# A change to a kernel

A Trainium2 kernel in raw Bass. Each change is traced through the code before it is run; then its result is given, and at the end why.

## The inputs

From the reference program:

~~~python
kernel_name = 'mk_sandwich_d1_jaxref_r4_e6cff5'
~~~

The reference program's inputs, by name, type and shape:

~~~text
L0_attn_x: float32 [8, 2048, 256]
L0_attn_Wk: float32 [256, 256]
L0_attn_Wq: float32 [256, 256]
L0_attn_Wv: float32 [256, 256]
L0_attn_Wo: float32 [256, 256]
L0_attn_bo: float32 [256]
L0_ffn_W_r: float32 [256, 256]
L0_ffn_W_k: float32 [256, 256]
L0_ffn_W_v: float32 [256, 256]
L0_ffn_mu_r: float32 [256]
L0_ffn_mu_k: float32 [256]
~~~

## The kernel

This version passes the check below. Parts that the changes do not touch are left out, as marked.

~~~python
from contextlib import ExitStack
import concourse.bass as bass
from concourse import mybir
F32 = mybir.dt.float32
F16 = mybir.dt.float16
ALU = mybir.AluOpType
ACT = mybir.ActivationFunctionType
AX = mybir.AxisListType
P = 128
HALF = P // 2
def sandwich(nc, x, Wk, Wq, Wv, Wo, bo, W_r, W_k, W_v, mu_r, mu_k, out):
    B, L, A = x.shape
    H, HS, M, ITERS = 16, 16, 64, 6
    KB = A // P
    HB = H // KB
    PAIRS, PB = H // 2, H // 2 // KB
    CH = 512
    NC, NT = L // CH, CH // P
    DEN = L // M
    TM = P // DEN
    EPS = 1e-5
    QSCALE = HS ** -0.5
    assert HS * HB == P and M == HALF and NC == 4 and NT == 4
    ctx = ExitStack()
    with ctx:
        def sb(name, shape, dt=F32, c=ctx):
            return c.enter_context(nc.sbuf_tensor(name, shape, dt))
        def sem(name):
            return ctx.enter_context(nc.semaphore(name))
        bank = [ctx.enter_context(nc.psum_tensor(f"bank{i}", [P, 512], F32)) for i in range(2)]
        wide = [ctx.enter_context(nc.psum_tensor(f"wide{i}", [P, 1024], F32)) for i in range(2)]
        acc = [ctx.enter_context(nc.psum_tensor(f"acc{i}", [P, 512], F32)) for i in range(2)]
        lm_dram = nc.dram_tensor("landmarks", [B, P, 4 * KB * M], F16).ap()
        zt_dram = nc.dram_tensor("inverse", [B, P, PAIRS * M], F32).ap()
        ident = sb("ident", [P, P])
        pool_w = sb("pool_w", [P, 2 * M - TM])
# ... lines 37 to 45 left out
        WS = 16.0
        w16 = sb("w16", [P, 3, 2, KB, A], F16)
# ... lines 48 to 55 left out
        w16_hi = sem("w16_hi")
        w16_lo = sem("w16_lo")
        sel_made = sem("sel_made")
        eyes_made = sem("eyes_made")
# ... lines 60 to 63 left out
        mv1 = [sb(f"mv1{n}", [P, L // P, 2]) for n in range(B)]
        rstd1 = [sb(f"rstd1{n}", [P, L // P]) for n in range(B)]
        part1 = ctx.enter_context(ExitStack())
        GR = 4
        ROWS = range(GR)
        NTL = NC * NT
        wq = sb("wq", [P, KB, A], c=part1)
        wk = sb("wk", [P, KB, A], c=part1)
        wv = sb("wv", [P, KB, A], c=part1)
        wnat = sb("wnat", [P, 3, KB, A], c=part1)
        NX1 = 3
# ... lines 75 to 84 stand in the diff
        qbd = [sb(f"qbd{i}", [P, KB, HB, M], c=part1) for i in range(2)]
        X = [sb(f"X{s}", [P, PAIRS, M], c=part1) for s in ROWS]
        XT = [sb(f"XT{s}", [P, PAIRS, M], c=part1) for s in ROWS]
        mx = [sb(f"mx{s}", [P, PAIRS], c=part1) for s in ROWS]
        rsum1 = [sb(f"rsum1{s}", [P, PAIRS], c=part1) for s in ROWS]
        rcp1 = [sb(f"rcp1{s}", [P, PAIRS], c=part1) for s in ROWS]
        rc1 = [sb(f"rc1{s}", [P, 2, PAIRS], c=part1) for s in ROWS]
        cm = [sb(f"cm{s}", [PAIRS, 2, 2], c=part1) for s in ROWS]
        cg = [sb(f"cg{s}", [PAIRS, 2, 2], c=part1) for s in ROWS]
        gb = [sb(f"gb{s}", [PAIRS, 2, M], c=part1) for s in ROWS]
        gcol = [sb(f"gcol{s}", [P, PAIRS], c=part1) for s in ROWS]
# ... lines 96 to 102 left out
        pb = [[bank[0][:, :], bank[1][:, :]], [wide[0][:, 0:512], wide[0][:, 512:1024]],
              [wide[1][:, 0:512], wide[1][:, 512:1024]], [acc[0][:, :], acc[1][:, :]]]
        p_in = [sem(f"p_in{s}") for s in ROWS]
        p_pooled = sem("p_pooled")
        p_zero = sem("p_zero")
        p_pe = sem("p_pe")
        p_act = sem("p_act")
        p_dve = sem("p_dve")
        lm_out = sem("lm_out")
        zt_out = sem("zt_out")
        pe_steps = ([(n, s) for n in ("lT", "qk", "logits", "XT", "sums", "g") for s in ROWS]
                    + [(n, i, s) for i in range(ITERS) for names in (["S"], ["T2"], ["T3"], ["Z", "ZT"])
                       for s in ROWS for n in names if not (n == "Z" and i == ITERS - 1)])
        act_steps = ([(n, s) for names in (["ln", "rstd"], ["xlT"], ["ql", "kl", "lm"], ["exp"], ["XT", "XThi"],
                                           ["Zhi", "ZThi"])
                      for s in ROWS for n in names]
                     + [(n, i, s) for i in range(ITERS) for names in (["S"], ["ZTbd"], ["T2"], ["T3"], ["Z", "ZT"])
                        for s in ROWS for n in names
# ... lines 121 to 138 stand in the diff
        xin = [sb(f"xin{i}", [P, NT, A], c=part2) for i in range(2)]
        xhat = [sb(f"xhat{i}", [P, NT, A], c=part2) for i in range(2)]
        xT = sb("xT", [P, 2, KB, CH], F16, c=part2)
        qh = sb("qh", [P, KB, L], F16, c=part2)
        ql = sb("ql", [P, KB, L], F16, c=part2)
        kh = sb("kh", [P, KB, CH], F16, c=part2)
        kl = sb("kl", [P, KB, CH], F16, c=part2)
# ... lines 146 to 175 left out
        def hold(eng):
            eng.sem_inc(held[eng.engine], 1)
        class Norm:
# ... lines 179 to 201 left out
            def root(self, act, g, c):
                act.wait_ge(self.rstd_made, g)
                act.wait_ge(self.mv_made, g + 1)
                nc.scalar.activation(self.ln[:, :], self.mv[c % self.copies][:, :, 1], ACT.Ln,
                                     bias=EPS).then_inc(self.ln_made, 1)
                act.wait_ge(self.ln_made, g + 1)
                nc.scalar.activation(self.rstd[c % self.copies][:, :], self.ln[:, :], ACT.Exp,
                                     scale=-0.5).then_inc(self.rstd_made, 1)
# ... lines 210 to 312 left out
        for key in order:
            used[key] = Use(counted)
            counted = tuple(n + u for n, u in zip(counted, USES.get(key[0], (0, 0, 0))))
        class At:
            def __init__(self, b):
                self.b = b
            def __getitem__(self, key):
                return used[key[0], key[1], self.b - (key[2] if len(key) > 2 else 0)]
        def part2_program(eng, stage):
            for name, c, b in order:
                if name in stage:
# ... lines 324 to 329 stand in the diff
                sp.dma_start(wnat[:, w, :, :], src.rearrange("(k p) n -> p k n", p=P)).then_inc(weights_in, 16)
            sp.dma_start(bo_all[:, :], bo.rearrange("(a n) -> a n", a=1).to_broadcast([P, A])).then_inc(weights_in, 16)
            for w, src in enumerate([mu_r, mu_k]):
# ... lines 333 to 344 stand in the diff
                    hold(sp)
                    sp.dma_start(lm_dram[bass.ds(n, 1)].rearrange("a p n -> p (a n)"),
# ... lines 347 to 355 stand in the diff
                    for h in range(HB):
                        q, j = h // 2, h % 2
                        r = slice(32 * slot + HS * j, 32 * slot + HS * (j + 1))
                        sp.dma_start(q_stack[r, q::PB, j * M:(j + 1) * M],
                                     src[h * HS:(h + 1) * HS, t, 0, :, :]).then_inc(q_stack_in, 16)
            def load_bd(dst, lo, key, b, done):
                n = 2 if lo else 1
                src = lm_dram[bass.ds(b, 1)].rearrange("a p (t w k m) -> p (a t) w k m", t=2, w=2, k=KB)
                for h in range(HB):
                    r = slice(h * HS, (h + 1) * HS)
                    for t in range(n):
                        sp.dma_start(dst[r, t, :, h % 2, :], src[r, t, key, :, :]).then_inc(done, 16)
            def stage_X(at, b, c):
                if b > 0 or c >= 2:
                    sp.wait_ge(x_applied, b * NC + c - 1)
                src = x[bass.ds(b, 1), c * CH:(c + 1) * CH, :].rearrange("a (t p) n -> p (a t) n", p=P)
                sp.dma_start(xin[c % 2][:, :, :], src).then_inc(x_in[c % 2], 16)
            def stage_Q(at, b, c):
                if b > 0:
                    for w in range(2):
                        sp.wait_ge(wide_drained[w], at["B2", NC - 1, 1].wide + 1)
                else:
                    sp.wait_ge(bd_cleared, 2)
                load_bd(q_bd, False, 0, b, q_bd_in)
            def stage_K(at, b, c):
                if b > 0:
                    for w in range(2):
                        sp.wait_ge(wide_drained[w], at["C2", NC - 1, 1].wide + 1)
                else:
                    sp.wait_ge(bd_cleared, 2)
                load_bd(kA_bd, False, 1, b, kA_bd_in)
            def stage_S(at, b, c):
                if b > 0:
                    for w in range(2):
                        sp.wait_ge(wide_drained[w], at["FS", 7, 1].wide + 1)
                else:
                    sp.wait_ge(stack_cleared, 1)
                load_q_stack(b)
            def stage_AK(at, b, c):
                for k in range(KB):
                    sp.wait_ge(acc_drained[k], at["AK", c].acc + 1)
                for slot, src in enumerate((kh, kh, kl)):
                    for q in range(PB):
                        sp.dma_start(k_stack[32 * slot:32 * slot + 32, q::PB, c * CH:(c + 1) * CH],
                                     src[32 * q:32 * q + 32, :, :]).then_inc(k_stack_in, 16)
            def stage_Z(at, b, c):
                if b > 0:
                    sp.wait_ge(k_bd_free, b)
                    sp.wait_ge(zt_free, b)
                else:
                    sp.wait_ge(setup2, 3)
                load_bd(kE_bd, True, 1, b, kE_bd_in)
                sp.dma_start(zt[:, :, :].rearrange("p a m -> p (a m)"),
                             zt_dram[bass.ds(b, 1)].rearrange("a p n -> p (a n)")).then_inc(zt_in, 16)
            def stage_E(at, b, c):
                sp.wait_ge(xm_made, b * NC + c)
                hold(sp)
                src = x[bass.ds(b, 1), c * CH:(c + 1) * CH, :].rearrange("a (t p) n -> p (a t) n", p=P)
                sp.dma_start(xres[:, :, :], src).then_inc(res_in[c % 2], 16)
            def stage_GA(at, b, c):
                sp.wait_ge(fin_made, b * NC + c + 1)
                hold(sp)
                dst = out[bass.ds(b, 1), c * CH:(c + 1) * CH, :].rearrange("a (t p) n -> p (a t) n", p=P)
                sp.dma_start(dst, ob[c % 2][:, :, :]).then_inc(fin_out[c % 2], 16)
            part2_program(sp, {"X": stage_X, "Q": stage_Q, "K": stage_K, "S": stage_S, "KC": stage_AK, "Z": stage_Z,
                               "XR": stage_E, "GO": stage_GA})
            for i in range(2):
                sp.wait_ge(fin_out[i], 16 * B * NC // 2)
        @block.gpsimd
        def _(pool):
            g = nc.gpsimd
            g.memset(ident[:, :], 0.0).then_inc(const_made, 1)
            g.memset(pool_w[:, :], 1.0 / DEN).then_inc(const_made, 1)
# ... lines 429 to 434 left out
            g.affine_select(out=pool_w[:, :], in_=pool_w[:, :], compare_op=ALU.is_ge, fill=0.0, base=DEN * o,
                            pattern=[[-DEN, 2 * M - TM]], channel_multiplier=1).then_inc(const_made, 1)
            pool.wait_ge(const_made, 6)
            g.affine_select(out=pool_w[:, :], in_=pool_w[:, :], compare_op=ALU.is_ge, fill=0.0,
                            base=DEN - 1 - DEN * o, pattern=[[DEN, 2 * M - TM]],
# ... lines 440 to 443 left out
            g.affine_select(out=head_mask[:, :], in_=head_mask[:, :], compare_op=ALU.is_ge, fill=0.0,
                            base=HS - 1, pattern=[[HS, HB]], channel_multiplier=-1).then_inc(const_made, 1)
            op = ones_pair[:, :].rearrange("p (h d) -> p h d", h=2)
            g.affine_select(out=op, in_=op, compare_op=ALU.is_ge, fill=0.0, base=0,
                            pattern=[[-M, 2], [0, HS]], channel_multiplier=1).then_inc(const_made, 1)
            pool.wait_ge(const_made, 10)
            g.affine_select(out=op, in_=op, compare_op=ALU.is_ge, fill=0.0, base=M - 1,
# ... lines 451 to 461 stand in the diff
            g.memset(kA_bd[:, :, :, :, :], 0.0).then_inc(bd_cleared, 1)
            g.memset(q_stack[:, :, :], 0.0).then_inc(stack_cleared, 1)
            g.memset(vv[:, :, :, HS:HS + 1], 1.0).then_inc(setup2, 1)
            g.memset(kE_bd[:, :, :, :, :], 0.0).then_inc(setup2, 1)
            g.memset(wbd[:, :, :, :], 0.0).then_inc(setup2, 1)
            pool.wait_ge(bd_cleared, 2)
            pool.wait_ge(stack_cleared, 1)
# ... lines 469 to 480 left out
            def stage_T(at, b, c):
# ... lines 482 to 486 left out
                g.tensor_tensor(xkT[:, :, :], x2T[:, :, 1:CH + 1], x2T[:, :, 0:CH],
                                ALU.subtract).then_inc(dx_made, 1)
# ... lines 489 to 494 left out
        def _(act):
            sc = nc.scalar
            nc.scalar.preload_act_table_set("natural_log_exp_and_others")
            for w, dst in enumerate([wrT, wkT, wvT]):
                act.wait_ge(wT_full, w + 1)
                sc.activation(dst[:, :, :], wide[w % 2][:, 0:KB * A].rearrange("p (k n) -> p k n", k=KB),
                              ACT.Copy).then_inc(wT_drained, 1)
# ... lines 502 to 516 stand in the diff
                    qk = pb[s][0][:, 0:2 * KB * M].rearrange("p (a k m) -> p a k m", a=2, k=KB)
                    sc.activation(qlT[s][:, 0, :, :], qk[:, 0, :, :], ACT.Copy, scale=QSCALE).then_inc(p_act, 1)
                    sc.activation(qlT[s][:, 1, :, :], qk[:, 1, :, :], ACT.Copy).then_inc(p_act, 1)
                    act.wait_ge(p_act, of(act_steps, i, "kl", s))
                    act.wait_ge(lm_out, 16 * GR * i)
                    sc.activation(lm16[s][:, 0:2, :, :], qlT[s][:, :, :, :], ACT.Copy).then_inc(p_act, 1)
                for s in ROWS:
                    act.wait_ge(p_dve, of(dve_steps, i, "shift", s))
                    sc.activation(X[s][:, :, :], X[s][:, :, :], ACT.Exp).then_inc(p_act, 1)
                for s in ROWS:
                    act.wait_ge(p_pe, of(pe_steps, i, "XT", s))
                    sc.activation(XT[s][:, :, :], pm(pb[s][0]), ACT.Copy).then_inc(p_act, 1)
                    act.wait_ge(p_act, of(act_steps, i, "XT", s))
                    sc.activation(ST_d[s][:, :, 0, :], XT[s][:, :, :], ACT.Copy, scale=XS).then_inc(p_act, 1)
                for s in ROWS:
                    act.wait_ge(p_dve, of(dve_steps, i, "gXT", s))
                    sc.activation(Z_d[s][:, :, 0, :], XT[s][:, :, :], ACT.Copy, scale=ZS).then_inc(p_act, 1)
                    sc.activation(ZT_d[s][:, :, 0, :], X[s][:, :, :], ACT.Copy, scale=ZS).then_inc(p_act, 1)
                def high(name, it, s, dst, src, scale):
                    act.wait_ge(p_pe, of(pe_steps, i, name, it, s))
                    sc.activation(dst[s][:, :, 0, :], pm(src), ACT.Copy, scale=scale).then_inc(p_act, 1)
                for it in range(ITERS):
                    for s in ROWS:
                        high("S", it, s, ST_d, pb[s][0], SS / (XS * ZS))
                    if it < ITERS - 1:
                        for s in ROWS:
                            if it == 0:
                                act.wait_ge(p_dve, of(dve_steps, i, "ZTlo", s))
                            else:
                                act.wait_ge(p_dve, of(dve_steps, i, "ZTlo", it - 1, s))
                            act.wait_ge(p_zero, 3 * GR)
                            for j in range(2):
                                r = slice(j * HALF, (j + 1) * HALF)
                                ins = sc.activation(ZT_bd[s][r, :, :, j * M:(j + 1) * M], ZT_d[s][r, :, :, :], ACT.Copy)
                            ins.then_inc(p_act, 1)
                    for s in ROWS:
                        high("T2", it, s, ST_d, pb[s][1], -1.0 / SS)
                    for s in ROWS:
                        high("T3", it, s, ST_d, pb[s][0], 1.0 / SS)
                    if it < ITERS - 1:
# ... lines 557 to 570 stand in the diff
                u = at["R", c].bank
                for k in range(KB):
                    act.wait_ge(bank_full[k], u + 1)
                    sc.activation(xT[:, 0, k, :], bank[k][:, :], ACT.Copy).then_inc(x_hi, 1)
            def stage_AQ(at, b, c):
                u = at["AQ", c].bank
                for k in range(KB):
                    act.wait_ge(bank_full[k], u + 1)
                    sc.activation(qh[:, k, c * CH:(c + 1) * CH], bank[k][:, :], ACT.Copy,
                                  scale=QSCALE / WS).then_inc(q_hi, 1)
            def stage_AK(at, b, c):
                a = at["AK", c].acc
                act.wait_ge(k_stack_in, 16 * NKS * (b * NC + c))
                for k in range(KB):
                    act.wait_ge(acc_full[k], a + 1)
                    sc.activation(kh[:, k, :], acc[k][:, :], ACT.Copy, scale=1.0 / WS).then_inc(k_hi, 1)
            def stage_AV(at, b, c):
                u = at["AV", c].bank
                for j in range(2):
                    act.wait_ge(bank_full[j], u + 1)
                    sc.activation(vv[:, c * NT + 2 * j:c * NT + 2 * j + 2, :, 0:HS],
                                  bank[j][:, :].rearrange("p (t h d) -> p t h d", t=2, h=H), ACT.Copy,
                                  scale=1.0 / WS)\
                        .then_inc(bank_drained[j], 1)
            def stage_FS(at, b, i):
                if i or b:
                    act.wait_ge(acc_full[1], (at["FV", i - 1] if i else at["FV", 7, 1]).acc + 1)
                for w in range(2):
                    act.wait_ge(wide_full[w], at["FS", i].wide + 1)
                    sc.activation(e3[w][:, :], wide[w][:, :], ACT.Exp).then_inc(wide_drained[w], 1)
# ... lines 601 to 608 left out
            def stage_D(at, b, c):
                u = at["D", c]
                for j in range(2):
                    act.wait_ge(bank_full[j], u.bank + 1)
                    sc.activation(m1T[:, j * 256:(j + 1) * 256], bank[j][:, 0:256], ACT.Copy).then_inc(bank_drained[j], 1)
            def scores(at, c, k):
                u = at[f"E{k + 1}", c]
                for w in range(2):
                    j = 2 * k + w
                    act.wait_ge(wide_full[w], u.wide + 1)
                    sc.activation(p1[:, 2 * j:2 * j + 2, :], wide[w][:, :].rearrange("p (a n) -> p a n", a=2),
                                  ACT.Exp).then_inc(wide_drained[w], 1)
# ... lines 621 to 632 left out
            def stage_T(at, b, c):
                u, n = at["T", c].bank, b * NC + c
                act.wait_ge(carry, n + 1)
                for k in range(KB):
                    act.wait_ge(bank_full[k], u + 1)
                    sc.activation(x2T[:, k, 1:CH + 1], bank[k][:, :], ACT.Copy).then_inc(bank_drained[k], 1)
            def stage_GR(at, b, c):
                u, n = at["GR", c].bank, b * NC + c
                act.wait_ge(norm_f.stats_made, n)
                for j in range(2):
                    act.wait_ge(bank_full[j], u + 1)
                    sc.activation(sg[:, 2 * j:2 * j + 2, :], bank[j][:, :].rearrange("p (t n) -> p t n", t=2),
                                  ACT.Exp, scale=-1.0).then_inc(bank_drained[j], 1)
            def stage_GK(at, b, c):
# ... lines 647 to 650 left out
                for k in range(KB):
                    act.wait_ge(acc_full[k], a + 1)
                    sc.activation(ka[:, k, :], acc[k][:, :], ACT.Relu).then_inc(acc_drained[k], 1)
                for k in range(KB):
                    act.wait_ge(acc_drained[k], a + 1)
                sc.activation(ka[:, :, :], ka[:, :, :], ACT.Square).then_inc(ka_made, 1)
            def stage_GB(at, b, c):
# ... lines 658 to 660 left out
                sc.activation(sg[:, :, :], sg[:, :, :], ACT.Ln, bias=1.0).then_inc(sg_ln, 1)
                act.wait_ge(sg_ln, n + 1)
                sc.activation(sg[:, :, :], sg[:, :, :], ACT.Exp, scale=-1.0).then_inc(sg_made, 1)
# ... lines 664 to 673 left out
        def _(dve):
            v = nc.vector
            dve.wait_ge(const_made, NCONST)
            v.tensor_copy(ident16[:, :], ident[:, :]).then_inc(eyes_made, 1)
            for dst, scale in ((eye7, -7.0 * SS), (eye15, 15.0 * SS * SS), (eye13, 13.0 * SS * SS)):
                v.tensor_scalar(dst[:, :], eye[:, :], scale, None, ALU.mult).then_inc(eyes_made, 1)
            dve.wait_ge(eyes_made, 4)
            v.tensor_reduce(sel4[:, :], ident[:, :].rearrange("p (q r) -> p r q", q=PB)[:, 0:2 * KB, :], AX.X,
                            ALU.add).then_inc(sel_made, 1)
            dve.wait_ge(sel_made, 1)
# ... lines 684 to 726 stand in the diff
                    v.tensor_tensor(lm16[s][:, 2:4, :, :], qlT[s][:, :, :, :], lm16[s][:, 0:2, :, :],
                                    ALU.subtract).then_inc(p_dve, 1)
                    if s >= 2:
                        dve.wait_ge(p_pe, of(pe_steps, i, "logits", s - 2))
                    for k in range(KB):
                        ins = v.tensor_tensor(qbd[s % 2][:, k, :, :],
                                              qlT[s][:, 0, k, :].unsqueeze(1).to_broadcast([P, HB, M]),
                                              head_mask[:, :].unsqueeze(2).to_broadcast([P, HB, M]), ALU.mult)
                    ins.then_inc(p_dve, 1)
                for s in ROWS:
                    dve.wait_ge(p_pe, of(pe_steps, i, "logits", s))
                    dve.wait_ge(zt_out, 16 * GR * i)
                    v.tensor_reduce(mx[s][:, :], pm(pb[s][1]), AX.X, ALU.max).then_inc(p_dve, 1)
                    done("max", s)
                    v.tensor_tensor(X[s][:, :, :], pm(pb[s][1]), mx[s][:, :].unsqueeze(2).to_broadcast(full),
                                    ALU.subtract).then_inc(p_dve, 1)
                for s in ROWS:
                    dve.wait_ge(p_act, of(act_steps, i, "exp", s))
                    v.tensor_reduce(rsum1[s][:, :], X[s][:, :, :], AX.X, ALU.add).then_inc(p_dve, 1)
# ... lines 746 to 748 left out
                    v.tensor_tensor(X[s][:, :, :], X[s][:, :, :], rcp1[s][:, :].unsqueeze(2).to_broadcast(full),
                                    ALU.mult).then_inc(p_dve, 1)
                    done("X", s)
                    v.tensor_reduce(rc1[s][:, 0, :], X[s][:, :, :], AX.X, ALU.add).then_inc(p_dve, 1)
                def low(hi_key, dst, src, scale):
                    dve.wait_ge(p_act, of(act_steps, i, *hi_key))
                    v.scalar_tensor_tensor(out=dst[:, :, 1, :], in0=src, scalar=scale, in1=dst[:, :, 0, :],
                                           op0=ALU.mult, op1=ALU.subtract).then_inc(p_dve, 1)
# ... lines 757 to 763 left out
                for s in ROWS:
                    dve.wait_ge(p_act, of(act_steps, i, "XT", s))
                    v.tensor_reduce(rc1[s][:, 1, :], XT[s][:, :, :], AX.X, ALU.add).then_inc(p_dve, 1)
                    low(("XThi", s), ST_d[s], XT[s][:, :, :], XS)
                    blocks(("XTlo", s), XT_bd[s], ST_d[s])
                for s in ROWS:
                    dve.wait_ge(p_pe, of(pe_steps, i, "sums", s))
                    v.tensor_reduce(cm[s][:, :, :], pb[s][1][0:PAIRS, 0:2 * P]
                                    .rearrange("p (a h m) -> p a h m", a=2, h=2), AX.X, ALU.max).then_inc(p_dve, 1)
                    done("cm", s)
                    v.tensor_tensor(cg[s][:, 0, :], cm[s][:, 0, :], cm[s][:, 1, :], ALU.mult).then_inc(p_dve, 1)
                    done("cg", s)
                    v.reciprocal(cg[s][:, 1, :], cg[s][:, 0, :]).then_inc(p_dve, 1)
                    done("cr", s)
                    v.tensor_copy(gb[s][:, :, :], cg[s][:, 1, :].unsqueeze(2).to_broadcast([PAIRS, 2, M]))\
                        .then_inc(p_dve, 1)
                for s in ROWS:
                    dve.wait_ge(p_pe, of(pe_steps, i, "g", s))
                    v.tensor_copy(gcol[s][:, :], pb[s][1][:, 0:PAIRS]).then_inc(p_dve, 1)
                    done("gcol", s)
                    gc = gcol[s][:, :].unsqueeze(2).to_broadcast(full)
                    v.tensor_tensor(X[s][:, :, :], X[s][:, :, :], gc, ALU.mult).then_inc(p_dve, 1)
                    v.tensor_tensor(XT[s][:, :, :], XT[s][:, :, :], gc, ALU.mult).then_inc(p_dve, 1)
# ... lines 787 to 801 stand in the diff
                            low(("ZT", it, s), ZT_d[s], pm(pb[s][0]), 0.25 / SS)
                        else:
# ... lines 804 to 811 stand in the diff
                if b or c >= 2:
                    u = (at["R", c - 2] if c >= 2 else at["R", c + 2, 1]).bank
                    for k in range(KB):
                        dve.wait_ge(bank_full[k], u + 1)
                dve.wait_ge(x_in[c % 2], 16 * (b * 2 + c // 2 + 1))
                for t in range(NT):
                    ins = v.tensor_scalar(xhat[c % 2][:, t, :], xin[c % 2][:, t, :], mv1[b][:, c * NT + t, 0:1],
                                          rstd1[b][:, c * NT + t:c * NT + t + 1], ALU.subtract, ALU.mult)
                ins.then_inc(x_applied, 1)
            def stage_R(at, b, c):
                for k in range(KB):
                    dve.wait_ge(x_hi, (b * NC + c) * KB + k + 1)
                    v.tensor_tensor(xT[:, 1, k, :], bank[k][:, :], xT[:, 0, k, :],
                                    ALU.subtract).then_inc(bank_drained[k], 1)
            def stage_AQ(at, b, c):
                span = slice(c * CH, (c + 1) * CH)
                for k in range(KB):
                    dve.wait_ge(q_hi, (b * NC + c) * KB + k + 1)
                    v.scalar_tensor_tensor(out=ql[:, k, span], in0=bank[k][:, :], scalar=QSCALE / WS, in1=qh[:, k, span],
                                           op0=ALU.mult, op1=ALU.subtract).then_inc(bank_drained[k], 1)
            def stage_AK(at, b, c):
                for k in range(KB):
                    dve.wait_ge(k_hi, (b * NC + c) * KB + k + 1)
                    v.scalar_tensor_tensor(out=kl[:, k, :], in0=acc[k][:, :], scalar=1.0 / WS, in1=kh[:, k, :],
                                           op0=ALU.mult, op1=ALU.subtract).then_inc(acc_drained[k], 1)
# ... lines 837 to 846 left out
            def row_maxima(at, b, c, half):
                u = at[f"B{half + 1}", c]
                for j in (2 * half, 2 * half + 1):
                    dve.wait_ge(wide_full[j % 2], u.wide + 1)
                    v.tensor_reduce(m3[:, 2 * j:2 * j + 2, c], wide[j % 2][:, :].rearrange("p (a n) -> p a n", a=2),
                                    AX.X, ALU.max).then_inc(wide_drained[j % 2], 1)
            def token_maxima(at, b, c, half):
                u = at[f"C{half + 1}", c]
                tiles = slice(c * NT + 2 * half, c * NT + 2 * half + 2)
                for w in range(2):
                    dve.wait_ge(wide_full[w], u.wide + 1)
                    v.tensor_reduce(m1[:, tiles, 2 * w:2 * w + 2, :].rearrange("p t q x -> p q t x"),
                                    wide[w][:, :].rearrange("p (q t x m) -> p q t x m", q=2, t=2, m=M),
                                    AX.X, ALU.max).then_inc(wide_drained[w], 1)
# ... lines 861 to 925 left out
            def stage_G2(at, b, c):
# ... lines 927 to 929 left out
                for j in range(2):
                    dve.wait_ge(bank_full[j], u + 1)
                    v.tensor_tensor(ob[c % 2][:, 2 * j:2 * j + 2, :], bank[j][:, :].rearrange("p (t n) -> p t n", t=2),
                                    sg[:, 2 * j:2 * j + 2, :], ALU.mult).then_inc(bank_drained[j], 1)
# ... lines 934 to 949 left out
        def _(pe):
            mm = nc.tensor.matmul
            tr = nc.tensor.transpose
# ... lines 953 to 963 left out
            def heads(dst, left, right, sem_value=None):
                for a in range(PAIRS):
                    for j in range(2):
                        r = slice(j * HALF, (j + 1) * HALF)
                        ins = mm(dst[r, a * M:(a + 1) * M], left[r, a, :], right(r, a), start=True, stop=True)
                return ins
            pe.wait_ge(eyes_made, 4)
            def product(dst, left, right, added=()):
                for a in range(PAIRS):
                    terms = [(scaled(a), identity) for scaled, identity in added]
                    terms += [(left[:, a, 0, :], right[:, a, 0, :]), (left[:, a, 0, :], right[:, a, 1, :]),
                              (left[:, a, 1, :], right[:, a, 0, :])]
                    for n, (l, r) in enumerate(terms):
                        ins = mm(dst[:, a * M:(a + 1) * M], l, r, start=(n == 0), stop=(n == len(terms) - 1))
                return ins
            for i in range(B // GR):
# ... lines 980 to 993 stand in the diff
                    for a, w in enumerate((wq, wk)):
                        for o in range(KB):
                            for k in range(KB):
                                ins = mm(pb[s][0][:, (a * KB + o) * M:(a * KB + o + 1) * M],
                                         w[:, k, o * P:(o + 1) * P], xlT[s][:, k, :], start=(k == 0), stop=(k == KB - 1))
                    ins.then_inc(p_pe, 1)
                for s in ROWS:
                    pe.wait_ge(p_dve, of(dve_steps, i, "qbd", s))
                    for a in range(PAIRS):
                        k, j = a // PB, a % PB
                        ins = mm(pb[s][1][:, a * M:(a + 1) * M],
                                 qbd[s % 2][:, k, 2 * j:2 * j + 2, :].rearrange("p h m -> p (h m)"), qlT[s][:, 1, k, :],
                                 start=True, stop=True)
                    ins.then_inc(p_pe, 1)
                for s in ROWS:
                    pe.wait_ge(p_dve, of(dve_steps, i, "X", s))
                    hold(pe)
                    heads(pb[s][0], X[s], lambda r, a: ident[r, r]).then_inc(p_pe, 1)
                for s in ROWS:
                    pe.wait_ge(p_dve, of(dve_steps, i, "cs", s))
                    for a in range(2):
                        ins = tr(pb[s][1][0:PAIRS, a * P:(a + 1) * P], rc1[s][:, a, :], ident[:, :])
                    ins.then_inc(p_pe, 1)
                for s in ROWS:
                    pe.wait_ge(p_dve, of(dve_steps, i, "gb", s))
                    mm(pb[s][1][:, 0:PAIRS], gb[s][:, :, :].rearrange("p h m -> p (h m)"), ident[0:PAIRS, 0:PAIRS],
                       start=True, stop=True).then_inc(p_pe, 1)
                for it in range(ITERS):
                    for s in ROWS:
                        key = ("ZTlo", s) if it == 0 else ("ZTlo", it - 1, s)
                        pe.wait_ge(p_dve, of(dve_steps, i, *key))
                        product(pb[s][0], XT_bd[s], Z_d[s]).then_inc(p_pe, 1)
                    for s in ROWS:
                        pe.wait_ge(p_dve, of(dve_steps, i, "Sbd", it, s))
                        product(pb[s][1], ST_bd[s], ST_d[s],
                                [(lambda a: ident16[:, :], eye15[:, :]),
                                 (lambda a: ST_bd[s][:, a, 0, :], eye7[:, :]),
                                 (lambda a: ST_bd[s][:, a, 1, :], eye7[:, :])]).then_inc(p_pe, 1)
                    for s in ROWS:
                        pe.wait_ge(p_dve, of(dve_steps, i, "T2lo", it, s))
                        product(pb[s][0], ST_bd[s], ST_d[s],
                                [(lambda a: ident16[:, :], eye13[:, :])]).then_inc(p_pe, 1)
                    for s in ROWS:
                        pe.wait_ge(p_dve, of(dve_steps, i, "T3bd", it, s))
                        if it < ITERS - 1:
# ... lines 1039 to 1046 stand in the diff
            def stage_R(at, b, c):
                u, n = at["R", c], b * NC + c
                pe.wait_ge(x_applied, n + 1)
                for k in range(KB):
                    pe.wait_ge(bank_drained[k], u.bank)
                    for t in range(NT):
                        ins = tr(bank[k][:, t * P:(t + 1) * P], xhat[c % 2][:, t, k * P:(k + 1) * P], ident[:, :])
                    ins.then_inc(bank_full[k], 1)
            def project(w, dst, drained, n, full, c):
                for o in range(KB):
                    pe.wait_ge(drained[o], n)
                    for i, (k, wt, xt) in enumerate(TERMS):
# ... lines 1059 to 1309 left out
~~~

## The check

Each version is built for the chip and then run in the instruction-level simulator with its race detector on. The run must end, and the outputs must be finite and agree with the reference within bounds. A version can fail by a data race, a semaphore race, a deadlock, NaN or inf, wrong values, a read of memory that it has not written, or a refusal by the build. The simulator fills memory that was never written with NaN and refuses most reads of bytes that still belong to an earlier tile.

## Change 1, to the kernel above

~~~diff
--- before.py
+++ after.py
@@ -75,10 +75,10 @@
         x1in = [sb(f"x1in{i}", [P, NTL, A], c=part1) for i in range(NX1)]
         st1 = [sb(f"st1{s}", [P, NTL, 6], c=part1) for s in ROWS]
         ln1 = [sb(f"ln1{s}", [P, NTL], c=part1) for s in ROWS]
-        pw = [sb(f"pw{i}", [P, NTL * (M + TM)], c=part1) for i in range(2)]
-        stl = [sb(f"stl{s}", [M, 6], c=part1) for s in ROWS]
-        mvl = [sb(f"mvl{s}", [M, 2], c=part1) for s in ROWS]
-        xl = [sb(f"xl{s}", [M, A], c=part1) for s in ROWS]
+        pw = [sb(f"pw{i}", [P, NTL * 32 + 4 * TM], c=part1) for i in range(2)]
+        stl = [sb(f"stl{s}", [P, 6], c=part1) for s in ROWS]
+        mvl = [sb(f"mvl{s}", [P, 2], c=part1) for s in ROWS]
+        xl = [sb(f"xl{s}", [P, A], c=part1) for s in ROWS]
         xlT = [sb(f"xlT{s}", [P, KB, M], c=part1) for s in ROWS]
         qlT = [sb(f"qlT{s}", [P, 2, KB, M], c=part1) for s in ROWS]
         lm16 = [sb(f"lm16{s}", [P, 4, KB, M], F16, c=part1) for s in ROWS]
@@ -121,18 +121,40 @@
                         if not (n in ("Z", "ZT", "ZTbd") and i == ITERS - 1)])
         STATS = ([("st", 0), ("st", 1)] + [k for s in range(2, GR) for k in (("pw", s - 2), ("st", s))]
                  + [("pw", GR - 2), ("pw", GR - 1)])
-        dve_steps = ([(n, s) for name, s in STATS for n in (("st", "mv") if name == "st" else ("pw",))]
-                     + [(n, s) for names in (["stl", "mvl", "xl"], ["lmlo", "qbd"],
-                                           ["max", "shift"], ["sum", "rcp", "X", "rs"], ["cs", "XTlo", "XTbd"],
-                                           ["cm", "cg", "cr", "gb"], ["gcol", "gX", "gXT"], ["Zlo", "ZTlo"])
-                      for s in ROWS for n in names]
-                     + [(n, i, s) for i in range(ITERS)
-                        for names in (["Slo", "Sbd"], ["T2lo"], ["T3lo", "T3bd"], ["Zlo", "ZTlo"])
-                        for s in ROWS for n in names if not (n == "Zlo" and i == ITERS - 1)])
+        FRONT = [(n, s) for names in (["stl", "mvl", "xl"], ["lmlo", "qbd"], ["max", "shift"], ["sum", "rcp", "X", "rs"],
+                                      ["cs", "XTlo", "XTbd"], ["cm", "cg", "cr", "gb"], ["gcol", "gX", "gXT"],
+                                      ["Zlo", "ZTlo"])
+                 for s in ROWS for n in names]
+        PHASES = (["Slo", "Sbd"], ["T2lo"], ["T3lo", "T3bd"], ["Zlo", "ZTlo"])
+        def stat_steps(s):
+            return [("st", s, q) for q in range(NQ)] + [("mv", s)]
+        NQ = 4
+        AHEAD = [[k] for s in range(GR - 1) for k in stat_steps(s)] + [[], [("pw", 0)], [("pw", 1)]]
+        AHEAD += [[] for _ in range(4 * ITERS - len(AHEAD))]
+        STATS = [[k for name, s in STATS for k in (stat_steps(s) if name == "st" else [(name, s)])],
+                 stat_steps(GR - 1) + [("pw", GR - 2), ("pw", GR - 1)]]
+        dve_steps, act_order = [], []
+        for i in range(B // GR):
+            dve_steps += [(i, *k) for k in STATS[i] + FRONT]
+            for it in range(ITERS):
+                for ph, names in enumerate(PHASES):
+                    dve_steps += [(i, n, it, s) for s in ROWS for n in names if not (n == "Zlo" and it == ITERS - 1)]
+                    if i == 0:
+                        dve_steps += [(1, *k) for k in AHEAD[4 * it + ph]]
+        pe_steps = [(i, *k) for i in range(B // GR) for k in pe_steps]
+        roots = [("ln", GR - 1), ("rstd", GR - 1)]
+        for i in range(B // GR):
+            act_order += [(i, *k) for k in act_steps if len(k) == 2 and (k[0] not in ("ln", "rstd") or i == 0 or k in roots)]
+            for it in range(ITERS):
+                act_order += [(i, *k) for k in act_steps if len(k) == 3 and k[1] == it]
+                if i == 0 and 1 <= it < GR:
+                    act_order += [(1, "ln", it - 1), (1, "rstd", it - 1)]
+        act_steps = act_order
+        place = {id(steps): {k: n + 1 for n, k in enumerate(steps)} for steps in (pe_steps, act_steps, dve_steps)}
         def pm(t):
             return t.rearrange("p (a m) -> p a m", a=PAIRS)
         def of(steps, i, *key):
-            return i * len(steps) + steps.index(key) + 1
+            return place[id(steps)][(i, *key)]
         part2 = ctx.enter_context(ExitStack())
         block = ctx.enter_context(nc.Block())
         part1.close()
@@ -324,6 +346,14 @@
                     stage[name](At(b), b, c)
         @block.sync
         def _(sp):
+            def load_rows(i, rows):
+                for s in rows:
+                    n = i * GR + s
+                    sp.wait_ge(p_pooled, i * GR + max(s + 1 - NX1, 0))
+                    hold(sp)
+                    sp.dma_start(x1in[s % NX1][:, :, :], x[bass.ds(n, 1)].rearrange("a (t p) n -> p (a t) n", p=P))\
+                        .then_inc(p_in[s], 16)
+            load_rows(0, [0])
             for w, (dst, src) in enumerate([(wq, Wq), (wk, Wk), (wv, Wv), (wo, Wo)]):
                 sp.dma_start(dst[:, :, :], src.rearrange("(k p) n -> p k n", p=P)).then_inc(weights_in, 16)
             for w, src in enumerate([W_r, W_k, W_v]):
@@ -333,12 +363,7 @@
                 sp.dma_start(mu[:, w, :], src.rearrange("(k p) -> p k", p=P),
                              allow_slow_non_contiguous=True).then_inc(weights_in, 16)
             for i in range(B // GR):
-                for s in ROWS:
-                    n = i * GR + s
-                    sp.wait_ge(p_pooled, i * GR + max(s + 1 - NX1, 0))
-                    hold(sp)
-                    sp.dma_start(x1in[s % NX1][:, :, :], x[bass.ds(n, 1)].rearrange("a (t p) n -> p (a t) n", p=P))\
-                        .then_inc(p_in[s], 16)
+                load_rows(i, range(0 if i else 1, GR))
                 for s in ROWS:
                     n = i * GR + s
                     sp.wait_ge(p_dve, of(dve_steps, i, "lmlo", s))
@@ -347,9 +372,9 @@
                                  lm16[s][:, :, :, :].rearrange("p a k m -> p (a k m)")).then_inc(lm_out, 16)
             sp.wait_ge(lm_out, 16 * B)
             sp.wait_ge(zt_out, 16 * B)
-            sp.wait_ge(p_pe, len(pe_steps) * B // GR)
-            sp.wait_ge(p_dve, len(dve_steps) * B // GR)
-            sp.wait_ge(p_act, len(act_steps) * B // GR)
+            sp.wait_ge(p_pe, len(pe_steps))
+            sp.wait_ge(p_dve, len(dve_steps))
+            sp.wait_ge(p_act, len(act_steps))
             def load_q_stack(b):
                 src = lm_dram[bass.ds(b, 1)].rearrange("a p (t w k m) -> p (a t) w k m", t=2, w=2, k=KB)
                 for slot, t in enumerate((0, 1, 0)):
@@ -451,11 +476,12 @@
                             pattern=[[M, 2], [0, HS]], channel_multiplier=-1).then_inc(const_made, 1)
             pool.wait_ge(const_made, 5)
             g.tensor_tensor(eye[:, :], ident[:, 0:M], ident[:, M:P], ALU.add).then_inc(const_made, 1)
+            pool.wait_ge(eyes_made, 4)
             for s in ROWS:
                 for t in (XT_bd, ST_bd, ZT_bd):
                     g.memset(t[s][:, :, :, :], 0.0).then_inc(p_zero, 1)
-            pool.wait_ge(p_pe, len(pe_steps) * B // GR)
-            pool.wait_ge(p_dve, len(dve_steps) * B // GR)
+            pool.wait_ge(p_pe, len(pe_steps))
+            pool.wait_ge(p_dve, len(dve_steps))
             pool.wait_ge(lm_out, 16 * B)
             pool.wait_ge(zt_out, 16 * B)
             g.memset(q_bd[:, :, :, :, :], 0.0).then_inc(bd_cleared, 1)
@@ -502,15 +528,18 @@
             act.wait_ge(weights_in, 16 * NW)
             for w, src in enumerate((wq, wk, wv)):
                 sc.activation(w16[:, w, 0, :, :], src[:, :, :], ACT.Copy, scale=WS).then_inc(w16_hi, 1)
+            def token_roots(i, s):
+                act.wait_ge(p_dve, of(dve_steps, i, "mv", s))
+                sc.activation(ln1[s][:, :], mv1[i * GR + s][:, :, 1], ACT.Ln, bias=EPS).then_inc(p_act, 1)
+                act.wait_ge(p_act, of(act_steps, i, "ln", s))
+                sc.activation(rstd1[i * GR + s][:, :], ln1[s][:, :], ACT.Exp, scale=-0.5).then_inc(p_act, 1)
             for i in range(B // GR):
-                for s in ROWS:
-                    act.wait_ge(p_dve, of(dve_steps, i, "mv", s))
-                    sc.activation(ln1[s][:, :], mv1[i * GR + s][:, :, 1], ACT.Ln, bias=EPS).then_inc(p_act, 1)
-                    act.wait_ge(p_act, of(act_steps, i, "ln", s))
-                    sc.activation(rstd1[i * GR + s][:, :], ln1[s][:, :], ACT.Exp, scale=-0.5).then_inc(p_act, 1)
+                for s in ROWS if i == 0 else [GR - 1]:
+                    token_roots(i, s)
                 for s in ROWS:
                     act.wait_ge(p_pe, of(pe_steps, i, "lT", s))
-                    sc.activation(xlT[s][:, :, :], pb[s][1][:, 0:KB * M].rearrange("p (k m) -> p k m", k=KB),
+                    sc.activation(xlT[s][:, :, :].rearrange("p k (g z) -> p k g z", g=4),
+                                  pb[s][1][:, 0:KB * P].rearrange("p (k g z) -> p k g z", k=KB, g=4)[:, :, :, 0:M // 4],
                                   ACT.Copy).then_inc(p_act, 1)
                 for s in ROWS:
                     act.wait_ge(p_pe, of(pe_steps, i, "qk", s))
@@ -557,14 +586,16 @@
                         for s in ROWS:
                             high("Z", it, s, Z_d, pb[s][1], 0.25 / SS)
                             high("ZT", it, s, ZT_d, pb[s][0], 0.25 / SS)
+                    if i == 0 and 1 <= it < GR:
+                        token_roots(1, it - 1)
                 for s in ROWS:
                     n = i * GR + s
                     act.wait_ge(p_dve, of(dve_steps, i, "ZTlo", ITERS - 1, s))
                     hold(act)
                     act.dma_start(zt_dram[bass.ds(n, 1)].rearrange("a p n -> p (a n)"),
                                   X[s][:, :, :].rearrange("p a m -> p (a m)")).then_inc(zt_out, 16)
-            act.wait_ge(p_pe, len(pe_steps) * B // GR)
-            act.wait_ge(p_dve, len(dve_steps) * B // GR)
+            act.wait_ge(p_pe, len(pe_steps))
+            act.wait_ge(p_dve, len(dve_steps))
             act.wait_ge(lm_out, 16 * B)
             act.wait_ge(zt_out, 16 * B)
             def stage_R(at, b, c):
@@ -684,43 +715,48 @@
             v.tensor_scalar(neg_sel[:, :, :, :], sel4[:, :].rearrange("p (k j) -> p k j", k=KB).unsqueeze(3)
                             .to_broadcast([P, KB, 2, M]), -1.0, None, ALU.mult).then_inc(sel_made, 1)
             full = [P, PAIRS, M]
-            for w, src in enumerate((wq, wk, wv)):
-                dve.wait_ge(w16_hi, w + 1)
-                v.scalar_tensor_tensor(out=w16[:, w, 1, :, :], in0=src[:, :, :], scalar=WS, in1=w16[:, w, 0, :, :],
-                                       op0=ALU.mult, op1=ALU.subtract).then_inc(w16_lo, 1)
             for i in range(2):
                 v.memset(pw[i][:, :], 0.0).then_inc(eyes_made, 1)
             dve.wait_ge(eyes_made, 4 + 2)
-            for i in range(B // GR):
-                def done(*k):
-                    dve.wait_ge(p_dve, of(dve_steps, i, *k))
-                for name, s in STATS:
-                    if name == "pw":
-                        dve.wait_ge(p_act, of(act_steps, i, "rstd", s))
-                        if s >= 2:
-                            dve.wait_ge(p_pooled, i * GR + s - 1)
-                        v.tensor_tensor(pw[s % 2][:, :].rearrange("p (t c) -> p t c", t=NTL)[:, :, 0:TM],
-                                        pool_w[:, M - TM:M].unsqueeze(1).to_broadcast([P, NTL, TM]),
-                                        rstd1[i * GR + s][:, :].unsqueeze(2).to_broadcast([P, NTL, TM]),
-                                        ALU.mult).then_inc(p_dve, 1)
-                        continue
+            def statistics(i, name, s, q=None):
+                if name == "pw":
+                    dve.wait_ge(p_act, of(act_steps, i, "rstd", s))
+                    if s >= 2:
+                        dve.wait_ge(p_pooled, i * GR + s - 1)
+                    v.tensor_tensor(pw[s % 2][:, :].rearrange("p (u c) -> p u c", u=4)[:, :, 0:4 * 32]
+                                    .rearrange("p u (g c) -> p u g c", g=4)[:, :, :, 0:TM],
+                                    pool_w[:, M - TM:M].unsqueeze(1).unsqueeze(1).to_broadcast([P, 4, 4, TM]),
+                                    rstd1[i * GR + s][:, :].rearrange("p (u g) -> p u g", u=4).unsqueeze(3)
+                                    .to_broadcast([P, 4, 4, TM]), ALU.mult).then_inc(p_dve, 1)
+                elif name == "st":
                     dve.wait_ge(p_in[s], 16 * (i + 1))
-                    for t in range(NTL):
+                    for t in range(q * NTL // NQ, (q + 1) * NTL // NQ):
                         ins = v.bn_stats(st1[s][:, t, :], x1in[s % NX1][:, t, :])
                     ins.then_inc(p_dve, 1)
-                    done("st", s)
+                else:
+                    dve.wait_ge(p_dve, of(dve_steps, i, "st", s, NQ - 1))
                     hold(dve)
                     for t in range(NTL):
                         ins = v.bn_aggr(mv1[i * GR + s][:, t, :], st1[s][:, t, :])
                     ins.then_inc(p_dve, 1)
+            for i in range(B // GR):
+                def done(*k):
+                    dve.wait_ge(p_dve, of(dve_steps, i, *k))
+                for key in STATS[i]:
+                    statistics(i, *key)
+                if i == 0:
+                    for w, src in enumerate((wq, wk, wv)):
+                        dve.wait_ge(w16_hi, w + 1)
+                        v.scalar_tensor_tensor(out=w16[:, w, 1, :, :], in0=src[:, :, :], scalar=WS, in1=w16[:, w, 0, :, :],
+                                               op0=ALU.mult, op1=ALU.subtract).then_inc(w16_lo, 1)
                 for s in ROWS:
                     dve.wait_ge(p_pooled, i * GR + s + 1)
-                    v.bn_stats(stl[s][:, :], pb[s][0][0:M, 0:A]).then_inc(p_dve, 1)
+                    v.bn_stats(stl[s][:, :], pb[s][0][:, 0:A]).then_inc(p_dve, 1)
                     done("stl", s)
                     hold(dve)
                     v.bn_aggr(mvl[s][:, :], stl[s][:, :]).then_inc(p_dve, 1)
                     done("mvl", s)
-                    v.tensor_scalar(xl[s][:, :], pb[s][0][0:M, 0:A], mvl[s][:, 0:1], None,
+                    v.tensor_scalar(xl[s][:, :], pb[s][0][:, 0:A], mvl[s][:, 0:1], None,
                                     ALU.subtract).then_inc(p_dve, 1)
                 for s in ROWS:
                     dve.wait_ge(p_act, of(act_steps, i, "lm", s))
@@ -787,15 +823,22 @@
                 for s in ROWS:
                     low(("Zhi", s), Z_d[s], XT[s][:, :, :], ZS)
                     low(("ZThi", s), ZT_d[s], X[s][:, :, :], ZS)
+                def ahead(it, phase):
+                    if i == 0:
+                        for key in AHEAD[4 * it + phase]:
+                            statistics(1, *key)
                 for it in range(ITERS):
                     for s in ROWS:
                         low(("S", it, s), ST_d[s], pm(pb[s][0]), SS / (XS * ZS))
                         blocks(("Slo", it, s), ST_bd[s], ST_d[s])
+                    ahead(it, 0)
                     for s in ROWS:
                         low(("T2", it, s), ST_d[s], pm(pb[s][1]), -1.0 / SS)
+                    ahead(it, 1)
                     for s in ROWS:
                         low(("T3", it, s), ST_d[s], pm(pb[s][0]), 1.0 / SS)
                         blocks(("T3lo", it, s), ST_bd[s], ST_d[s])
+                    ahead(it, 2)
                     for s in ROWS:
                         if it < ITERS - 1:
                             low(("Z", it, s), Z_d[s], pm(pb[s][1]), 0.25 / SS)
@@ -804,8 +847,9 @@
                             dve.wait_ge(p_pe, of(pe_steps, i, "ZT", it, s))
                             v.tensor_scalar(X[s][:, :, :], pm(pb[s][0]), 0.25 / (SS * ZS), None,
                                             ALU.mult).then_inc(p_dve, 1)
-            dve.wait_ge(p_act, len(act_steps) * B // GR)
-            dve.wait_ge(p_pe, len(pe_steps) * B // GR)
+                    ahead(it, 3)
+            dve.wait_ge(p_act, len(act_steps))
+            dve.wait_ge(p_pe, len(pe_steps))
             dve.wait_ge(lm_out, 16 * B)
             dve.wait_ge(zt_out, 16 * B)
             def stage_XA(at, b, c):
@@ -980,14 +1024,15 @@
                 for s in ROWS:
                     pe.wait_ge(p_dve, of(dve_steps, i, "pw", s))
                     for t in range(NTL):
-                        ins = mm(pb[s][0][0:M, 0:A], pw[s % 2][:, t * M:(t + 1) * M], x1in[s % NX1][:, t, :],
-                                 start=(t == 0), stop=(t == NTL - 1))
+                        g = t % 4
+                        ins = mm(pb[s][0][32 * g:32 * g + 32, 0:A], pw[s % 2][:, t * 32:(t + 1) * 32], x1in[s % NX1][:, t, :],
+                                 start=(t < 4), stop=(t >= NTL - 4))
                     ins.then_inc(p_pooled, 1)
                 for s in ROWS:
                     pe.wait_ge(p_dve, of(dve_steps, i, "xl", s))
                     hold(pe)
                     for k in range(KB):
-                        ins = tr(pb[s][1][:, k * M:(k + 1) * M], xl[s][:, k * P:(k + 1) * P], ident[0:M, 0:M])
+                        ins = tr(pb[s][1][:, k * P:(k + 1) * P], xl[s][:, k * P:(k + 1) * P], ident[:, :])
                     ins.then_inc(p_pe, 1)
                 for s in ROWS:
                     pe.wait_ge(p_act, of(act_steps, i, "xlT", s))
@@ -1039,8 +1084,8 @@
                             pe.wait_ge(p_act, of(act_steps, i, "ZTbd", it, s))
                             product(pb[s][1], ZT_bd[s], ST_d[s]).then_inc(p_pe, 1)
                         product(pb[s][0], ST_bd[s], ZT_d[s]).then_inc(p_pe, 1)
-            pe.wait_ge(p_act, len(act_steps) * B // GR)
-            pe.wait_ge(p_dve, len(dve_steps) * B // GR)
+            pe.wait_ge(p_act, len(act_steps))
+            pe.wait_ge(p_dve, len(dve_steps))
             pe.wait_ge(w16_lo, 3)
             pe.wait_ge(sel_made, 2)
             TERMS = [(k, wt, xt) for k in range(KB) for wt, xt in ((0, 0), (0, 1), (1, 0))]
~~~

### Trace

1. Hunks in order.
 - Buffers: `pw` becomes `[P, NTL * 32 + 4 * TM]`; `stl`, `mvl`, `xl` take 128 partitions.
 - Step lists: `dve_steps`, `act_steps`, `pe_steps` are explicit over both groups; `AHEAD` places group 1 statistics inside group 0's iterations; `of` uses `place`.
 - SP: `load_rows`, row 0 first; end waits use full list lengths.
 - Pool: extra `eyes_made` wait before the `p_zero` memsets; end waits.
 - ACT: `token_roots`, group 1 rows 0 to 2 moved into group 0; new `xlT` view; end waits.
 - DVE: `statistics`, `w16` low parts later, 128-partition `stl`/`mvl`/`xl`; `ahead(it, phase)` calls; end waits.
 - PE: pooling into four 32-partition strips of `pb[s][0]`; transposes use the full `ident`; end waits.

2. Sizes. `HS * HB == P` gives HB=8, so KB=2, A=256, PAIRS=8. L=4*512=2048, NTL=16, DEN=32, TM=4. `STATS` has two entries, so B // GR is taken as 2. `pw` is 512+16=528 elements, down from 16*68=1088. The partition growth of `stl`, `mvl` and `xl` costs no bytes per partition, since their free sizes are unchanged.

3. Does the pooled matmul still select the right weights? The write view has u stride 132 and g stride 32, so tile t=4u+g lands at 132u+32g..+4. The read block is 32t=128u+32g..+32, so the four columns sit at 4u..4u+4 inside it. For t=0 that is columns 0..4; for t=6 (u=1, g=2), address 196 in block 192..224, columns 4..8; for t=15, address 492 in block 480..512, columns 12..16. The remaining columns hold the `v.memset(pw[i][:, :], 0.0)` zeros. Every block is clean.

4. Are the strips legal as accumulation groups? Output starts at 32g are 0, 32, 64 and 96, which the Trainium skill (TensorE page) admits as column tiles. `start=(t < 4)` opens each strip once; `stop=(t >= NTL - 4)` closes each once. The PSUM page says a first matmul clears the bank only in the quadrants written on trn2, so t=1 does not clear strip 0. All four use the same 128 rows, so there are no differing row tiles. The last matmul increments `p_pooled`, and the TensorE page has matmuls completing in program order. This is sound.

5. Is the landmark order damaged? Tile t, column j was landmark 16u+4g+j. It now sits at partition 32g+4u+j. The transposes put it at column 32g+4u+j, and `[:, :, :, 0:M // 4]` packs it to 16g+4u+j. That is a permutation of 64 landmarks, applied to `xlT` before both the query and key products. Logits are permuted in rows and columns alike, the inverse likewise, and `lm_dram` and `zt_dram` carry the same order into part 2. Row maxima, sums and products over landmarks do not depend on the order. Strip rows 16..31 are zero and finite, with zero mean, and are dropped. Values hold.

6. SP and waits on input slots. Row 0 of group 1 uses `x1in[0]` after `p_pooled >= 4`; row 3 uses slot 0 after `p_pooled >= 5`, that is after group 1 row 0 is pooled. `AHEAD` covers only rows 0 to 2, whose loads need at most 4. Row 3's statistics are in `STATS[1]`. DVE reaches row 3 after group 0; PE pools row 0 with a `pw` already made. No cycle appears there.

7. ACT order. `mv` of rows 0, 1, 2 are `AHEAD` indices 4, 9, 14: iteration 1 phase 0, iteration 2 phase 1, iteration 3 phase 2. `token_roots(1, it - 1)` runs at the ends of iterations 1, 2, 3. `act_order` appends `ln`, `rstd` at those same places, and for group 1 keeps only row 3 at the head. Counts agree.

8. DVE positions. Group 0 has STATS 4*5+4=24 and FRONT 23*4=92, giving 116. Iterations 0 to 4 have 28 steps each. `AHEAD` indices 0..14 add 15 before iteration 4, and index 15 is empty, so 116+112+15=243 precede it. Phase 0 adds 8, giving 251; `(1, "pw", 0)` is 252. `T2lo` reaches 256; `(1, "pw", 1)` is 257. T3 and Z bring the count to 273. Iteration 5: Sbd 281, T2lo 285, T3bd 293, and the final `ZTlo` rows are 294, 295, 296, 297. Group 1's head is then four `st`, one `mv`, giving 302, and `pw` rows 2, 3 at 303, 304.

9. Moved signal: who relies on `pw` being last? PE's group 1 starts with `pe.wait_ge(p_dve, of(dve_steps, i, "pw", s))` and then writes `pb[s][0]` with `start=(t < 4)`. In the earlier version `pw` of group 1 followed every DVE step of group 0, so that wait also freed the banks. Now for s=0 it asks for 252.

10. Who still reads `pb[0][0]`? In the last iteration PE does `product(pb[s][0], ST_bd[s], ZT_d[s])`, then DVE does `dve.wait_ge(p_pe, of(pe_steps, i, "ZT", it, s))` and `v.tensor_scalar(X[s][:, :, :], pm(pb[s][0]), ...)`, whose completion makes `p_dve` 294 for s=0. This reads all 512 columns of `bank[0]`.

11. Does some other wait order them? PE's last wait in group 0 is `T3bd`, iteration 5, row 3, value 293, one short of 294. PE then issues row 3's product and enters group 1's pooling directly: the pooling hunk begins at line 980, right after `for i in range(B // GR):`, so no line is hidden between. The wait for 252 is already satisfied by 293. The pooling waits on no ACT semaphore, and no SP signal covers the read either: row 0's load needs only `p_pooled >= 4`, reached long before. So the PE write into `bank[0]` and the DVE read have no path between them.

12. The same for row 1: the read retires at 295, the pooling wait is 257, bank `wide[0][:, 0:512]`. Rows 2 and 3 wait for 303 and 304, which cover 296 and 297, and are ordered. Row 1's pooling comes before those waits, so they do not help it. Three row products lie between row 0's ZT signal and the pooling, which probably gives DVE time, but elapsed time is not an order. The PSUM page warns that a TensorE write and a VectorE read of one bank and quadrant must be guarded by a semaphore.

13. Remaining places. `pw[0]` rewritten at 252 was read by group 0 row 2's pooling, and DVE has passed `p_pooled >= 4` in FRONT. `w16_lo` moves later, and PE waits `w16_lo` 3 before part 2. Pool's `eyes_made` wait of 4 counts DVE increments alone, and the two `pw` memsets come after DVE's own wait for 4.

14. Weighing: layout, values and progress hold. The unordered PE write against the DVE read of `pb[0][0]`, then `pb[1][0]`, exists on every schedule, because the waited values 252 and 257 precede 294 and 295. A race report on PSUM at the start of group 1's pooling is the forecast.

Verdict before the run: it fails with a data race (chance of passing: 6 in 100).

### Result

The version failed with a data race.

~~~text
PsumBankConflict: PSUM bank conflict (core 0): PE WRITE(bank0) and the earlier DVE READ(bank0) both use PSUM bank 0, partitions 0-31, and nothing orders them: the earlier instruction is DVE instruction #550 and engine PE is only synchronized with DVE instructions through #549.
Prior Instruction I-6366 : DVE TensorScalarPtr wait:S[p_pe]>=137 out=[dt.float32@X0_set:[[512, 128], [1, 512]]] in=[dt.float32@bank0_set:[[512, 128], [1, 512]], 0.0009765625] op0=AluOpType.mult reverse0=False op1=AluOpType.bypass reverse1=False apply_transpose=False is_tensor_scalar_addr=False is_scalar_tensor_tensor=False is_tensor_tensor_scan=False negate_second_output=False  update:S[p_dve]++1
Current Instruction I-15211 :  PE Matmult wait:S[p_dve]>=252 out=[dt.float32@bank0_set:[[512, 32], [1, 256]]] in=[dt.float32@x1in0_set:[[4096, 128], [1, 256]], dt.float32@pw0_set:[[528, 128], [1, 32]]] start_tensor_calc=True stop_tensor_calc=False tile_size=(128, 32) tile_position=(0, 0) 
~~~

## Trying a fix

Steps 9 to 12 found this fault. PE's Matmult into bank0 waits for `p_dve` 252, while DVE TensorScalarPtr #550, which reads bank0, raises it to 294. PE's order reaches only #549, its 293. Row 1 has the same slip, 257 against 295.

~~~diff
--- before.py
+++ after.py
@@ -1024,4 +1024,6 @@
                 for s in ROWS:
                     pe.wait_ge(p_dve, of(dve_steps, i, "pw", s))
+                    if i > 0:
+                        pe.wait_ge(p_dve, of(dve_steps, i - 1, "ZTlo", ITERS - 1, s))
                     for t in range(NTL):
                         g = t % 4
~~~

Group 1's pooling of row s now waits for 294 + s, the DVE read that drains `pb[s][0]`, so rows 0 and 1 are ordered. That read waits only for products PE issued earlier, and DVE needs no group 1 pooling before it, so no cycle forms. Step lists and counts are unchanged. The remaining risk is a second fault behind the first, in group 1 or in code left out; the printed waits around `x1in`, `pw` and `pb[s][1]` look ordered. Chance of passing: 88 in 100.

The patched version passed the check.

The run confirms the cause and the cure: each group 1 pooling now follows the DVE read that drains its bank. The patched version was not run on a chip. For rows 2 and 3 the new wait adds nothing, since their `pw` waits of 303 and 304 already cover 296 and 297. Rows 0 and 1 lose only the unsafe overlap; the early statistics and `pw` stay. No printed line shows another place to mend.

## Why change 1 failed

The rule is that a semaphore must order two engines that use one bank and quadrant; the Trainium skill's PSUM page states it. In the passing kernel every `pw` of group 1 came after all DVE steps of group 0, so the wait for `pw` also covered group 0's last reads of the banks.

A chip can be harmed: by the PSUM page an overlap raises PSUM_COLLISION and spoils reads, and an earlier PE write would replace the product.

The trace in hindsight. The forecast before the first run was right. Steps 8 to 11 decided it, and they hold. Step 12's second fault, in row 1, is not named by the message but follows from the same lines; the patched version orders it too. That version's pass supports, within the simulator, steps 3 to 7 on layout, landmark order and progress. Step 2's two groups were inferred from `STATS`. Step 12's remark on elapsed time is a guess that the verdict did not use.

To carry over. When a producer step is moved earlier so that it overlaps the previous group, recount each wait on that step: check whether it also guarded the reuse of a PSUM bank, and which wait now covers the bank's last reader.
